# A change to a kernel

A Trainium2 kernel in Tile for eight cores. Each change is traced through the code before it is run; then its result is given, and at the end why.

## The inputs

From the reference program:

~~~python
kernel_name = 'mk_decoder_postln_d1_seqx_r4_a57417'
~~~

The reference program's inputs, by name, type and shape, before any split over the cores:

~~~text
x: bfloat16 [16, 256, 256]
ctx_1024: bfloat16 [16, 77, 256]
L0_attn_w_qkv: bfloat16 [768, 256]
L0_attn_w_out: bfloat16 [256, 256]
L0_attn_b_out: bfloat16 [256]
L0_xattn_Wq: bfloat16 [256, 256]
L0_xattn_bq: bfloat16 [256]
L0_xattn_Wk: bfloat16 [256, 256]
L0_xattn_bk: bfloat16 [256]
L0_xattn_Wv: bfloat16 [256, 256]
L0_xattn_bv: bfloat16 [256]
L0_ffn_ln1_weight: bfloat16 [256]
L0_ffn_ln1_bias: bfloat16 [256]
L0_ffn_ln2_weight: bfloat16 [256]
L0_ffn_ln2_bias: bfloat16 [256]
L0_ffn_qkv_weight: bfloat16 [384, 256]
L0_ffn_proj_weight: bfloat16 [256, 256]
L0_ffn_router_weight: bfloat16 [8, 256]
L0_ffn_moe_w1: bfloat16 [8, 256, 512]
L0_ffn_moe_w2: bfloat16 [8, 512, 256]
~~~

## The kernel

This version passes the check below.

~~~python
import numpy as np
import ml_dtypes
from concourse import mybir, bass
BF = mybir.dt.bfloat16
F32 = mybir.dt.float32
U32 = mybir.dt.uint32
AF = mybir.ActivationFunctionType
ALU = mybir.AluOpType
AX = mybir.AxisListType
EPS = 1e-5
ALL = [list(range(8))]
def input_shard_spec():
    b = ("core_a", "core_b", "hbm")
    return {"x": (b, None, None), "ctx_1024": (b, None, None)}
def _constants():
    p = np.arange(128)
    ident = np.eye(128)
    hmask = (p[:, None] // 16 == p[None, :] // 16).astype(np.float64)
    jt = np.arange(64) // 16
    kmask = np.where(p[:, None] < 64, 0.25, 1.0) * (p[:, None] // 16 % 4 == jt[None, :])
    seq = np.array([2 * (o % 8) + o // 8 for o in range(16)])
    neg = np.zeros((128, 128))
    neg[:16, :] = np.where(seq[:, None] > seq[p % 16][None, :], -1e30, 0.0)
    hot = np.zeros((128, 512))
    hot[:16, :] = np.arange(16)[:, None] == (np.arange(512)[None, :] % 16)
    cb = np.concatenate([hmask, kmask, neg, hot], 1).astype(ml_dtypes.bfloat16)
    eps = np.tile(np.array([[EPS, EPS * EPS, 1e-6, -1.0]]), (128, 1))
    iota = np.tile(np.arange(8)[None, :], (128, 1))
    cf = np.concatenate([eps, iota], 1).astype(np.float32)
    return ident.astype(ml_dtypes.bfloat16), cb, cf
def kernel(tc, ins, outs):
    nc = tc.nc
    out = outs[0]
    V, A, T, P, SP = nc.vector, nc.scalar, nc.tensor, nc.gpsimd, nc.sync
    id_np, cb_np, cf_np = _constants()
    id_d = nc.inline_tensor(id_np, name="id_tab")
    cb_d = nc.inline_tensor(cb_np, name="cb_tab")
    cf_d = nc.inline_tensor(cf_np, name="cf_tab")
    with (
        tc.sbuf_pool(name="sb", bufs=1) as sb,
        tc.sbuf_pool(name="wk", bufs=2) as wk,
        tc.psum_pool(name="ps", bufs=1) as pp,
    ):
        def psA(name, shape, dt=F32):
            return pp.tile(shape, dt, tag="A", bufs=3, name=name)
        def psH(name, shape, dt=F32):
            return pp.tile(shape, dt, tag="H", bufs=3, name=name)
        def psY(name, shape, dt=F32):
            return pp.tile(shape, dt, tag="Y", bufs=2, name=name)
        turn = [0]
        def psB(name, shape, dt=F32):
            turn[0] += 1
            return (psY if turn[0] % 5 in (2, 4) else psH)(name, shape, dt)
        t_in = sb.tile
        ident_t = t_in([128, 128], BF, name="ident")
        x_sb = t_in([128, 2, 2, 256], BF, name="x_sb")
        wkv = t_in([128, 4, 256], BF, name="wkv")
        wqq = t_in([128, 2, 256], BF, name="wqq")
        cb = t_in([128, 832], BF, name="cb")
        cf = t_in([128, 12], F32, name="cf")
        ctx = t_in([77, 2, 256], BF, name="ctx")
        wq = t_in([128, 2, 256], BF, name="wq")
        wkk = t_in([128, 2, 256], BF, name="wkk")
        wv = t_in([128, 2, 256], BF, name="wv")
        wo = t_in([128, 2, 256], BF, name="wo")
        vec = t_in([10, 128], BF, name="vec")
        brow = t_in([1, 2, 256], BF, name="brow")
        wf = t_in([128, 3, 256], BF, name="wf")
        wp = t_in([128, 2, 256], BF, name="wp")
        wr = t_in([8, 256], BF, name="wr")
        w1 = t_in([128, 8, 2, 512], BF, name="w1")
        w2 = t_in([128, 8, 4, 256], BF, name="w2")
        def rows(k):
            return ins[k].rearrange("(t p) c -> p t c", p=128)
        A.dma_start(out=ident_t[:], in_=id_d[:, :])
        SP.dma_start(out=x_sb[:, 0], in_=ins["x"][:, 0:128, :].rearrange("s p c -> p s c"))
        A.dma_start(out=wkv[:], in_=rows("L0_attn_w_qkv")[:, 2:6])
        SP.dma_start(out=x_sb[:, 1], in_=ins["x"][:, 128:256, :].rearrange("s p c -> p s c"))
        A.dma_start(out=wqq[:], in_=rows("L0_attn_w_qkv")[:, 0:2])
        SP.dma_start(out=cf[:], in_=cf_d[:, :])
        SP.dma_start(out=cb[:], in_=cb_d[:, :])
        SP.dma_start(out=wo[:], in_=rows("L0_attn_w_out"))
        SP.dma_start(out=wkk[:], in_=rows("L0_xattn_Wk"))
        SP.dma_start(out=wq[:], in_=rows("L0_xattn_Wq"))
        SP.dma_start(out=ctx[:], in_=ins["ctx_1024"].rearrange("s k c -> k s c"))
        P.dma_start(out=brow[:, 0, :], in_=ins["L0_attn_b_out"].rearrange("(o c) -> o c", o=1))
        for i, k in enumerate(["L0_xattn_bq", "L0_ffn_ln1_weight", "L0_ffn_ln1_bias", "L0_ffn_ln2_weight", "L0_ffn_ln2_bias"]):
            P.dma_start(out=vec[2 * i:2 * i + 2, :], in_=ins[k].rearrange("(t p) -> t p", p=128))
        P.dma_start(out=brow[:, 1, :], in_=ins["L0_xattn_bv"].rearrange("(o c) -> o c", o=1))
        SP.dma_start(out=wv[:], in_=rows("L0_xattn_Wv"))
        SP.dma_start(out=wf[:], in_=rows("L0_ffn_qkv_weight"))
        SP.dma_start(out=wp[:], in_=rows("L0_ffn_proj_weight"))
        SP.dma_start(out=wr[:], in_=ins["L0_ffn_router_weight"][:, :])
        for e in range(0, 8, 2):
            SP.dma_start(out=w1[:, e:e + 2], in_=ins["L0_ffn_moe_w1"][e:e + 2].rearrange("e (t p) f -> p e t f", p=128))
            SP.dma_start(out=w2[:, e:e + 2], in_=ins["L0_ffn_moe_w2"][e:e + 2].rearrange("e (t p) c -> p e t c", p=128))
        ident = ident_t[:]
        hmask = cb[:, 0:128]
        kmask = cb[:, 128:192]
        negm = cb[0:16, 192:320]
        hot = cb[0:16, 320:832]
        eps1 = cf[:, 0:1]
        eps2 = cf[:, 1:2]
        eps6 = cf[:, 2:3]
        neg1 = cf[:, 3:4]
        iota8 = cf[:, 4:12]
        A.preload_act_table_set("natural_log_exp_and_others")
        wz = t_in([128, 256], BF, name="wz")
        V.memset(wz[:], 0.5)
        onest = t_in([128, 512], BF, name="onest")
        V.memset(onest[:], 1.0)
        ones = onest[0:1, 0:128]
        mhalf = t_in([128, 8], F32, name="mhalf")
        P.memset(mhalf[:], -0.5)
        ebase = t_in([128, 8], F32, name="ebase")
        P.memset(ebase[:], float(np.e))
        identf_t = t_in([128, 128], F32, name="identf")
        P.tensor_copy(identf_t[:], ident)
        identf = identf_t[:]
        pw = psA("pw", [128, 256])
        for i in range(14):
            T.matmul(pw[:], wz[:, 0:128], wz[:], start=True, stop=True)
        nr = [t_in([128, 2, 256], BF, name=f"nr{h}") for h in range(2)]
        xr = [t_in([128, 2, 256], F32, name=f"xr{h}") for h in range(2)]
        every = [[t_in([128, 8, 256], BF, name=f"every{h}{s}") for s in range(2)] for h in range(2)]
        ev = [0]
        def evac(o, i):
            ev[0] ^= 1
            if ev[0]:
                V.tensor_copy(o, i)
            else:
                A.copy(o, i)
        with tc.collective(
            replica_groups=ALL,
            shared_outs=[t[:] for t in (*nr, *xr, *every[0], *every[1])],
            sems=9,
        ) as cc:
            xT = t_in([128, 2, 512], BF, name="xT")
            for h in range(2):
                pt = psA("pt", [128, 2, 256], BF)
                for s in range(2):
                    for kt in range(2):
                        T.transpose(pt[:, kt, s * 128:(s + 1) * 128], x_sb[:, h, s, kt * 128:(kt + 1) * 128], ident)
                evac(xT[:, :, h * 256:(h + 1) * 256], pt[:])
            wkvT = t_in([128, 2, 512], BF, name="wkvT")
            for kt in range(2):
                pt = psB("ptw", [128, 512], BF)
                for o in range(4):
                    T.transpose(pt[:, o * 128:(o + 1) * 128], wkv[:, o, kt * 128:(kt + 1) * 128], ident)
                evac(wkvT[:, kt, :], pt[:])
            wqT = t_in([128, 2, 256], BF, name="wqT")
            pt = psB("ptw", [128, 2, 256], BF)
            for kt in range(2):
                for o in range(2):
                    T.transpose(pt[:, kt, o * 128:(o + 1) * 128], wqq[:, o, kt * 128:(kt + 1) * 128], ident)
            evac(wqT[:], pt[:])
            def elu1(dst, src):
                e = wk.tile([128, 512], BF, name="elu_e", tag="elu_e")
                A.activation(e[:], src, AF.Exp, bias=neg1)
                V.scalar_tensor_tensor(dst, e[:], 1.0, src, ALU.min, ALU.max)
            k_sb = [t_in([128, 2, 256], BF, name=f"k_sb{h}") for h in range(2)]
            v_sb = [t_in([128, 2, 256], BF, name=f"v_sb{h}") for h in range(2)]
            qT = t_in([128, 2, 512], BF, name="qT")
            for h in range(2):
                pk = psB("pk", [128, 512])
                T.matmul(pk[:], ones, onest[0:1, :], start=True, stop=False, skip_group_check=True)
                for s in range(2):
                    t = (2 * h + s) * 128
                    for kt in range(2):
                        T.matmul(pk[:, s * 256:(s + 1) * 256], xT[:, kt, t:t + 128], wkvT[:, kt, 0:256], start=False, stop=kt == 1, skip_group_check=True)
                elu1(k_sb[h][:].rearrange("p s c -> p (s c)"), pk[:])
            for h in range(2):
                pvv = psA("pvv", [128, 2, 256])
                for s in range(2):
                    t = (2 * h + s) * 128
                    for kt in range(2):
                        T.matmul(pvv[:, s, :], xT[:, kt, t:t + 128], wkvT[:, kt, 256:512], start=kt == 0, stop=kt == 1)
                evac(v_sb[h][:], pvv[:])
            for h in range(2):
                pq = psB("pq", [128, 2, 256])
                T.matmul(pq[:].rearrange("p a t -> p (a t)"), ones, onest[0:1, :], start=True, stop=False, skip_group_check=True)
                for hh in range(2):
                    for kt in range(2):
                        T.matmul(pq[:, hh, :], wqT[:, kt, hh * 128:(hh + 1) * 128], xT[:, kt, h * 256:(h + 1) * 256], start=False, stop=kt == 1, skip_group_check=True)
                elu1(qT[:, h], pq[:].rearrange("p a t -> p (a t)"))
            pks = psA("pks", [128, 4, 128])
            pkv = psA("pkv", [128, 4, 128])
            for dst, rhs in ((pks, None), (pkv, v_sb)):
                for s in range(2):
                    for hh in range(2):
                        c = slice(hh * 128, (hh + 1) * 128)
                        for h in range(2):
                            r = onest[:, 0:128] if rhs is None else rhs[h][:, s, c]
                            T.matmul(dst[:, 2 * s + hh, :], k_sb[h][:, s, c], r, start=h == 0, stop=h == 1)
            ksm = t_in([128, 4, 128], BF, name="ksm")
            kvm = t_in([128, 4, 128], BF, name="kvm")
            V.tensor_tensor(ksm[:], pks[:], hmask.unsqueeze(1).to_broadcast([128, 4, 128]), ALU.mult)
            V.tensor_tensor(kvm[:], pkv[:], hmask.unsqueeze(1).to_broadcast([128, 4, 128]), ALU.mult)
            oT = t_in([128, 2, 2, 256], BF, name="oT")
            def linear(h, ps):
                pd = ps("pd", [128, 2, 2, 128])
                pn = ps("pn", [128, 2, 2, 128])
                for i, (dst, m) in enumerate(((pd, ksm), (pn, kvm))):
                    for hh in range(2):
                        for s in range(2):
                            t = (2 * hh + s) * 128
                            T.matmul(dst[:, hh, s, :], m[:, 2 * s + hh, :], qT[:, h, t:t + 128], start=True, stop=True)
                    if i == 0:
                        yield
                yield
                z = wk.tile([128, 512], F32, name="z", tag="z")
                A.activation(z[:], pd[:].rearrange("p a s t -> p (a s t)"), AF.Ln, bias=eps6)
                A.activation(z[:], z[:], AF.Exp, scale=-1.0)
                yield
                V.tensor_tensor(oT[:, h].rearrange("p a t -> p (a t)"), pn[:].rearrange("p a s t -> p (a s t)"), z[:], ALU.mult)
            woT = t_in([128, 2, 256], BF, name="woT")
            wvT = t_in([128, 2, 256], BF, name="wvT")
            def transposed(src, dst, ps):
                pt = ps("ptw", [128, 2, 256], BF)
                for kt in range(2):
                    for o in range(2):
                        T.transpose(pt[:, kt, o * 128:(o + 1) * 128], src[:, o, kt * 128:(kt + 1) * 128], ident)
                A.copy(dst[:], pt[:])
            ctxT = t_in([128, 2, 154], BF, name="ctxT")
            vT = t_in([128, 10], F32, name="vT")
            vTb = t_in([128, 10], BF, name="vTb")
            mth = t_in([128, 2, 256], BF, name="mth")
            mtl = t_in([128, 2, 256], BF, name="mtl")
            vvh = t_in([128, 2], BF, name="vvh")
            vvl = t_in([128, 2], BF, name="vvl")
            gh = t_in([128, 2, 154], BF, name="gh")
            gl = t_in([128, 2, 154], BF, name="gl")
            vrh = t_in([1, 154], BF, name="vrh")
            vrl = t_in([1, 154], BF, name="vrl")
            def key_prep():
                transposed(wo, woT, psY)
                pt = psH("ptw", [128, 2, 2, 78], BF)
                for kt in range(2):
                    for s in range(2):
                        T.transpose(pt[:, kt, s, 0:77], ctx[:, s, kt * 128:(kt + 1) * 128], ident[0:77, 0:77])
                V.tensor_copy(ctxT[:].rearrange("p a (s k) -> p a s k", s=2), pt[:, :, :, 0:77])
                pt = psH("ptw", [128, 10], BF)
                T.transpose(pt[:], vec[:, :], ident[0:10, 0:10])
                V.tensor_copy(vTb[:], pt[:])
                V.tensor_copy(vT[:], pt[:])
                yield
                pm = psH("pm", [128, 2, 256])
                for ct in range(2):
                    for d in range(2):
                        T.matmul(pm[:, ct, :], wkk[:, d, ct * 128:(ct + 1) * 128], wq[:, d, :], start=d == 0, stop=d == 1)
                yield
                A.copy(mth[:], pm[:])
                yield
                V.tensor_tensor(mtl[:], pm[:], mth[:], ALU.subtract)
                yield
                puv = psH("puv", [128, 2])
                for ct in range(2):
                    for d in range(2):
                        T.matmul(puv[:, ct:ct + 1], wkk[:, d, ct * 128:(ct + 1) * 128], vTb[:, d:d + 1], start=d == 0, stop=d == 1)
                pg = psH("pg", [128, 2, 154])
                for ct in range(2):
                    n = 0
                    for w in (mth, mtl):
                        for c2 in range(2):
                            T.matmul(pg[:, ct, :], w[:, c2, ct * 128:(ct + 1) * 128], ctxT[:, c2, :], start=n == 0, stop=n == 3)
                            n += 1
                yield
                V.tensor_copy(vvh[:], puv[:])
                V.tensor_tensor(vvl[:], puv[:], vvh[:], ALU.subtract)
                yield
                A.copy(gh[:], pg[:])
                yield
                V.tensor_tensor(gl[:], pg[:], gh[:], ALU.subtract)
                yield
                pr = psH("pr", [1, 154])
                n = 0
                for w in (vvh, vvl):
                    for c2 in range(2):
                        T.matmul(pr[:], w[:, c2:c2 + 1], ctxT[:, c2, :], start=n == 0, stop=n == 3)
                        n += 1
                yield
                A.copy(vrh[:], pr[:])
                V.tensor_tensor(vrl[:], pr[:], vrh[:], ALU.subtract)
            def moments(srcs, nm):
                n = len(srcs)
                st = wk.tile([128, n, 6], F32, name="st" + nm, tag="st", bufs=4)
                mv = wk.tile([128, n, 2], F32, name="mv" + nm, tag="mv", bufs=6)
                for i, src in enumerate(srcs):
                    V.bn_stats(st[:, i, :], src)
                for i in range(n):
                    V.bn_aggr(mv[:, i, :], st[:, i, :])
                return mv
            def neg_mr(mv, r, nm):
                nb = wk.tile([128, 2, 1], F32, name="nb" + nm, tag="nb", bufs=4)
                V.scalar_tensor_tensor(nb[:], mv[:, :, 0:1], -1.0, r, ALU.mult, ALU.mult)
                return nb
            x2f = t_in([128, 2, 2, 256], F32, name="x2f")
            ns = [t_in([128, 2, 256], BF, name=f"ns{h}") for h in range(2)]
            xs = [t_in([128, 2, 256], F32, name=f"xs{h}") for h in range(2)]
            vh = t_in([77, 2, 256], BF, name="vh")
            vl = t_in([77, 2, 256], BF, name="vl")
            def value_prep():
                transposed(wv, wvT, psH)
                yield
                pv = psY("pv", [77, 2, 256])
                for s in range(2):
                    for c2 in range(2):
                        T.matmul(pv[:, s, :], ctxT[:, c2, s * 77:(s + 1) * 77], wvT[:, c2, :], start=c2 == 0, stop=False)
                    T.matmul(pv[:, s, :], onest[0:1, 0:77], brow[:, 1, :], start=False, stop=True)
                A.copy(vh[:], pv[:])
                yield
                V.tensor_tensor(vl[:], pv[:], vh[:], ALU.subtract)
            def send(h):
                cc.remote_dma_broadcast_einops(nr[h][:], ns[h][:], remote_sem=cc.sems[2 * h], rearrange="R (b S) t c -> S (R b) t c")
                cc.remote_dma_broadcast_einops(xr[h][:], xs[h][:], remote_sem=cc.sems[2 * h + 1], rearrange="R (b S) t c -> S (R b) t c")
                cc.wait_inc(cc.sems[2 * h], 16, acquire=[nr[h][:]])
                cc.wait_inc(cc.sems[2 * h + 1], 16, acquire=[xr[h][:]])
            def stage2(h, ps):
                py = [ps("py", [128, 256]) for s in range(2)]
                for s in range(2):
                    T.matmul(py[s][:], ident, x_sb[:, h, s, :], start=True, stop=False)
                    T.matmul(py[s][:], ones, brow[:, 0, :], start=False, stop=False)
                    for hh in range(2):
                        T.matmul(py[s][:], oT[:, h, hh, s * 128:(s + 1) * 128], woT[:, hh, :], start=False, stop=hh == 1)
                yield
                mv = moments([py[0][:], py[1][:]], "1")
                yield
                r = wk.tile([128, 2, 1], F32, name="r1", tag="r1")
                A.activation(r[:], mv[:, :, 1:2], AF.Ln, bias=eps1)
                A.activation(r[:], r[:], AF.Exp, scale=-0.5)
                yield
                nb = neg_mr(mv, r[:], "1")
                yield
                V.tensor_scalar(x2f[:, h, 0, :], py[0][:], mv[:, 0, 0:1], r[:, 0], ALU.subtract, ALU.mult)
                A.activation(x2f[:, h, 1, :], py[1][:], AF.Identity, bias=nb[:, 1], scale=r[:, 1])
                yield
                px = ps("px", [128, 2, 2, 128])
                for s in range(2):
                    for kt in range(2):
                        T.transpose(px[:, s, kt, :], x2f[:, h, s, kt * 128:(kt + 1) * 128], identf)
                yield
                xh = wk.tile([128, 2, 2, 128], BF, name="xh", tag="xh")
                xl = wk.tile([128, 2, 2, 128], BF, name="xl", tag="xl")
                A.copy(xh[:], px[:])
                yield
                V.tensor_tensor(xl[:], px[:], xh[:], ALU.subtract)
                yield
                pc = ps("pc", [128, 2, 80])
                for s in range(2):
                    k = slice(s * 77, (s + 1) * 77)
                    for a, g in ((xh, gh), (xh, gl)):
                        for kt in range(2):
                            T.matmul(pc[:, s, 0:77], a[:, s, kt, :], g[:, kt, k], start=g is gh and kt == 0, stop=False)
                    T.matmul(pc[:, s, 0:77], ones, vrh[:, k], start=False, stop=False)
                    T.matmul(pc[:, s, 0:77], ones, vrl[:, k], start=False, stop=False)
                    for kt in range(2):
                        T.matmul(pc[:, s, 0:77], xl[:, s, kt, :], gh[:, kt, k], start=False, stop=kt == 1)
                yield
                nmx = wk.tile([128, 2], F32, name="nmx", tag="nmx")
                V.tensor_reduce(nmx[:], pc[:, :, 0:77], AX.X, ALU.max, negate=True)
                yield
                pe = wk.tile([128, 2, 77], BF, name="pe", tag="pe")
                sm = wk.tile([128, 2], F32, name="sm", tag="sm")
                for s in range(2):
                    A.activation(pe[:, s, :], pc[:, s, 0:77], AF.Exp, bias=nmx[:, s:s + 1], accum_out=sm[:, s:s + 1])
                yield
                rs = wk.tile([128, 2], F32, name="rsm", tag="rsm")
                V.reciprocal(rs[:], sm[:])
                yield
                ppt = ps("ppt", [77, 2, 128], BF)
                for s in range(2):
                    T.transpose(ppt[:, s, :], pe[:, s, :], ident)
                yield
                pT = wk.tile([77, 2, 128], BF, name="pT", tag="pT")
                V.tensor_copy(pT[:], ppt[:])
                yield
                po = ps("po", [128, 2, 256])
                for s in range(2):
                    T.matmul(po[:, s, :], pT[:, s, :], vh[:, s, :], start=True, stop=False)
                    T.matmul(po[:, s, :], pT[:, s, :], vl[:, s, :], start=False, stop=True)
                yield
                y2 = wk.tile([128, 2, 256], F32, name="y2", tag="y2")
                for s in range(2):
                    V.scalar_tensor_tensor(y2[:, s, :], po[:, s, :], rs[:, s:s + 1], x2f[:, h, s, :], ALU.mult, ALU.add)
                yield
                mv = moments([y2[:, 0, :], y2[:, 1, :]], "2")
                yield
                r = wk.tile([128, 4, 1], F32, name="r2", tag="r2")
                A.activation(r[:, 0:2], mv[:, :, 1:2], AF.Ln, bias=eps1)
                A.activation(r[:, 2:4], mv[:, :, 1:2], AF.Ln, bias=eps2, scale=1.0 + EPS)
                A.activation(r[:], r[:], AF.Exp, scale=-0.5)
                yield
                for s in range(2):
                    V.tensor_scalar(ns[h][:, s, :], y2[:, s, :], mv[:, s, 0:1], r[:, 2 + s], ALU.subtract, ALU.mult)
                for s in range(2):
                    P.tensor_scalar(xs[h][:, s, :], y2[:, s, :], mv[:, s, 0:1], r[:, s], ALU.subtract, ALU.mult)
                yield
                send(h)
            wqf = t_in([128, 2, 256], BF, name="wqf")
            wkvp = t_in([128, 2, 576], BF, name="wkvp")
            wpp = t_in([128, 2, 256], BF, name="wpp")
            wpT = t_in([64, 4, 256], BF, name="wpT")
            wrT = t_in([128, 2, 8], F32, name="wrT")
            def third_prep():
                for kt in range(2):
                    pt = psY("ptw", [128, 384], BF)
                    for o in range(3):
                        T.transpose(pt[:, o * 128:(o + 1) * 128], wf[:, o, kt * 128:(kt + 1) * 128], ident)
                    for ih in range(2):
                        A.mul(
                            wqf[:, kt, ih * 128:(ih + 1) * 128].rearrange("p (i j d) -> p i j d", i=2, j=4),
                            pt[:, 0:256].rearrange("p (j ih i d) -> p ih i j d", j=4, ih=2, i=2)[:, ih],
                            0.25,
                        )
                    diag = wkvp[:, kt, :].rearrange("p (j x) -> p j x", x=144)[:, :, 0:128].rearrange("p j (a y) -> p j a y", a=2)[:, :, :, 0:16]
                    A.copy(diag, pt[:, 256:384].rearrange("p (a j d) -> p j a d", a=2, j=4))
                    if kt:
                        yield
                pt = psY("ptw", [64, 4, 256], BF)
                for i in range(4):
                    for o in range(2):
                        T.transpose(pt[:, i, o * 128:(o + 1) * 128], wpp[:, o, i * 64:(i + 1) * 64], ident)
                A.copy(wpT[:], pt[:])
                yield
                pt = psY("ptw", [128, 2, 8], BF)
                for kt in range(2):
                    T.transpose(pt[:, kt, :], wr[:, kt * 128:(kt + 1) * 128], ident[0:8, 0:8])
                V.tensor_copy(wrT[:], pt[:])
            P.memset(wkvp[:], 0.0)
            for o in range(2):
                P.tensor_copy(wpp[:, o, :].rearrange("p (i j d) -> p j i d", i=4, j=4), wp[:, o, :].rearrange("p (j i d) -> p j i d", j=4, i=4))
            l2T = [t_in([128, 2, 256], BF, name=f"l2T{h}") for h in range(2)]
            acc = [t_in([128, 2, 256], F32, name=f"acc{h}") for h in range(2)]
            gw = [t_in([128, 2, 8], F32, name=f"gw{h}") for h in range(2)]
            def pow_rstd(mv, nm):
                n = mv.shape[1]
                ve = wk.tile([128, n, 1], F32, name="ve" + nm, tag="ve" + nm)
                r = wk.tile([128, n, 1], F32, name="r" + nm, tag="r" + nm)
                V.tensor_scalar(ve[:], mv[:, :, 1:2], EPS, None, ALU.add)
                P.tensor_tensor(r[:], ve[:], mhalf[:, 0:n].unsqueeze(2), ALU.pow)
                return r
            def act_rstd(mv, nm):
                r = wk.tile([128, 1, 1], F32, name="ra" + nm, tag="ra" + nm)
                A.activation(r[:], mv[:, :, 1:2], AF.Ln, bias=eps1)
                A.activation(r[:], r[:], AF.Exp, scale=-0.5)
                return r
            def attn(h):
                p1 = psH if h else psA
                tT = wk.tile([128, 2, 256], BF, name="tT", tag="tT")
                pts = []
                for kt in range(2):
                    pt = p1("pnt", [128, 256], BF)
                    for sl in range(2):
                        T.transpose(pt[:, sl * 128:(sl + 1) * 128], nr[h][:, sl, kt * 128:(kt + 1) * 128], ident)
                    pts.append(pt)
                yield
                for kt in range(2):
                    o = tT[:, kt, :].rearrange("p (b l r) -> p l r b", b=16, l=2)
                    i = pts[kt][:].rearrange("p (l r b) -> p l r b", l=2, r=8)
                    w, b = vT[:, 2 + kt:3 + kt], vT[:, 4 + kt:5 + kt]
                    if kt or h:
                        A.activation(o, i, AF.Identity, bias=b, scale=w)
                    else:
                        V.tensor_scalar(o, i, w, b, ALU.mult, ALU.add)
                yield
                pk = [p1("pk3", [128, 2, 256]) for u in range(2)]
                pq = [psY("pq3", [128, 2, 128]) for u in range(2)]
                for u in range(2):
                    for ih in range(2):
                        for kt in range(2):
                            T.matmul(pq[u][:, ih, :], wqf[:, kt, ih * 128:(ih + 1) * 128], tT[:, kt, u * 128:(u + 1) * 128], start=kt == 0, stop=kt == 1)
                for j in range(4):
                    for kt in range(2):
                        T.matmul(pk[j // 2][:, j % 2, :], wkvp[:, kt, j * 128:(j + 1) * 128], tT[:, kt, :], start=kt == 0, stop=kt == 1)
                yield
                q3 = wk.tile([64, 16, 2, 2, 16], BF, name="q3", tag="q3")
                for u in range(2):
                    for il in range(2):
                        o = q3[:, 8 * u:8 * u + 8, :, il, :].rearrange("p b a s -> p a b s")
                        i = pq[u][64 * il:64 * il + 64].rearrange("p a (b s) -> p a b s", b=8)
                        A.copy(o, i)
                yield
                kv = wk.tile([128, 16, 4, 16], BF, name="kv", tag="kv")
                for u in range(2):
                    o = kv[:, :, 2 * u:2 * u + 2, :].rearrange("p b j t -> p j b t")
                    i = pk[u][:].rearrange("p j (b t) -> p j b t", b=16)
                    if u or h:
                        A.copy(o, i)
                    else:
                        V.tensor_copy(o, i)
                yield
                pS = p1("pS", [128, 512])
                T.matmul(pS[:], negm, hot, start=True, stop=False, skip_group_check=True)
                for b in range(16):
                    lhs = q3[:, b].rearrange("p a l s -> p (a l s)")
                    pb = 64 * (b // 2 % 2)
                    cg = 64 * (b // 4 * 2 + b % 2)
                    T.matmul(pS[pb:pb + 64, cg:cg + 64], lhs, kv[0:64, b].rearrange("p j t -> p (j t)"), start=False, stop=True, skip_group_check=True)
                yield
                pV = psY("pV", [128, 8, 64], BF)
                for g in range(8):
                    T.transpose(pV[:, g, :], kv[64:128, 2 * g:2 * g + 2].rearrange("p b j t -> p (b j t)"), ident[64:128, 64:128])
                vb = wk.tile([128, 8, 64], BF, name="vb", tag="vb")
                A.copy(vb[:], pV[:])
                yield
                S3 = pS[:].rearrange("p (g t) -> p g t", t=16)
                mx = wk.tile([128, 32], F32, name="mx", tag="mx")
                V.tensor_reduce(mx[:], S3, AX.X, ALU.max)
                yield
                sd = wk.tile([128, 512], F32, name="sd", tag="sd")
                V.tensor_tensor(sd[:].rearrange("p (g t) -> p g t", t=16), S3, mx[:].unsqueeze(2).to_broadcast([128, 32, 16]), ALU.subtract)
                yield
                se = wk.tile([128, 512], BF, name="se", tag="se")
                se3 = se[:].rearrange("p (g t) -> p g t", t=16)
                A.activation(se[:], sd[:], AF.Exp)
                yield
                ssum = wk.tile([128, 32], F32, name="ssum", tag="ssum")
                V.tensor_reduce(ssum[:], se3, AX.X, ALU.add)
                V.reciprocal(ssum[:], ssum[:])
                yield
                pb3 = wk.tile([128, 512], BF, name="pb3", tag="pb3")
                V.tensor_tensor(pb3[:].rearrange("p (g t) -> p g t", t=16), se3, ssum[:].unsqueeze(2).to_broadcast([128, 32, 16]), ALU.mult)
                yield
                pT3 = wk.tile([128, 512], BF, name="pT3", tag="pT3")
                for u in range(2):
                    pP = psA("pP", [128, 256], BF)
                    for g in range(2):
                        c = (2 * u + g) * 128
                        T.transpose(pP[:, g * 128:(g + 1) * 128], pb3[:, c:c + 128], ident)
                    if u:
                        A.copy(pT3[:, 256:512], pP[:])
                    else:
                        V.tensor_copy(pT3[:, 0:256], pP[:])
                yield
                aT = wk.tile([64, 4, 16, 16], BF, name="aT", tag="aT")
                for r in range(2):
                    pO = psA("pO", [64, 8, 64])
                    rr = slice(64 * r, 64 * r + 64)
                    for g in range(8):
                        T.matmul(pO[:, g, :], vb[rr, g, :], pT3[rr, g * 64:(g + 1) * 64], start=True, stop=True)
                    src = pO[:].rearrange("p g (i s) -> p i s g", i=4)
                    dst = aT[:].rearrange("p i s (g r) -> p r i s g", r=2)[:, r]
                    if r:
                        A.copy(dst, src)
                    else:
                        V.tensor_copy(dst, src)
                yield
                mvs, rr2, n2s, l2fs, pls, hids = [], [], [], [], [], []
                pfs = [psA("pf", [128, 256]) for sl in range(2)]
                for sl in range(2):
                    for i in range(4):
                        lhs = aT[:, i, sl * 8:(sl + 1) * 8, :].rearrange("p s b -> p (s b)")
                        T.matmul(pfs[sl][:], lhs, wpT[:, i, :], start=i == 0, stop=i == 3)
                def hidden(sl):
                    hid = wk.tile([128, 256], F32, name="hid", tag="hid", bufs=3)
                    V.tensor_tensor(hid[:], pfs[sl][:], xr[h][:, sl, :], ALU.add)
                    hids.append(hid)
                def stats(sl):
                    mv = moments([hids[sl][:]], "3")
                    rr2.append(pow_rstd(mv, "3") if h or sl else act_rstd(mv, "3"))
                    P.tensor_tensor(acc[h][:, sl, :], hids[sl][:], xr[h][:, sl, :], ALU.add)
                    mvs.append(mv)
                def normed(sl):
                    n2 = wk.tile([128, 256], F32, name="n2", tag="n2")
                    V.tensor_scalar(n2[:], hids[sl][:], mvs[sl][:, 0, 0:1], rr2[sl][:, 0], ALU.subtract, ALU.mult)
                    pl = [psA("pl", [128, 128]) for kt in range(2)]
                    for kt in range(2):
                        T.transpose(pl[kt][:], n2[:, kt * 128:(kt + 1) * 128], identf)
                    return pl
                hidden(0)
                stats(0)
                yield
                hidden(1)
                yield
                for sl in range(2):
                    pl = normed(sl)
                    yield
                    if sl == 0:
                        stats(1)
                        yield
                    c = slice(sl * 128, (sl + 1) * 128)
                    l2f = wk.tile([128, 2, 128], F32, name="l2f", tag="l2f")
                    for kt in range(2):
                        w, b = vT[:, 6 + kt:7 + kt], vT[:, 8 + kt:9 + kt]
                        if kt:
                            A.activation(l2T[h][:, kt, c], pl[kt][:], AF.Identity, bias=b, scale=w)
                        else:
                            V.tensor_scalar(l2T[h][:, kt, c], pl[kt][:], w, b, ALU.mult, ALU.add)
                    yield
                    for kt in range(2):
                        w, b = vT[:, 6 + kt:7 + kt], vT[:, 8 + kt:9 + kt]
                        V.tensor_scalar(l2f[:, kt, :], pl[kt][:], w, b, ALU.mult, ALU.add)
                    yield
                    pr = psA("prr", [128, 8])
                    for kt in range(2):
                        T.matmul(pr[:], l2f[:, kt, :], wrT[:, kt, :], start=kt == 0, stop=kt == 1)
                    lg = wk.tile([128, 8], F32, name="lg", tag="lg")
                    V.tensor_copy(lg[:], pr[:])
                    m8 = wk.tile([128, 8], F32, name="m8", tag="m8")
                    i8 = wk.tile([128, 8], U32, name="i8", tag="i8")
                    V.max_with_indices(m8[:], i8[:], lg[:])
                    yield
                    ge = wk.tile([128, 8], F32, name="ge", tag="ge")
                    gd = wk.tile([128, 8], F32, name="gd", tag="gd")
                    gs = wk.tile([128, 1], F32, name="gs", tag="gs")
                    V.tensor_scalar(ge[:], m8[:], m8[:, 0:1], None, ALU.subtract)
                    A.activation(ge[:], ge[:], AF.Tanh, scale=0.5)
                    V.tensor_scalar(gd[:], ge[:], -1.0, 1.0, ALU.mult, ALU.add)
                    V.reciprocal(gd[:], gd[:])
                    V.scalar_tensor_tensor(ge[:], ge[:], 1.0, gd[:], ALU.add, ALU.mult)
                    V.tensor_reduce(gs[:], ge[:], AX.X, ALU.add)
                    V.reciprocal(gs[:], gs[:])
                    f2 = wk.tile([128, 2], F32, name="f2", tag="f2")
                    V.tensor_copy(f2[:], i8[:, 0:2])
                    V.tensor_scalar(ge[:, 0:2], ge[:, 0:2], gs[:], None, ALU.mult)
                    g1 = wk.tile([128, 8], F32, name="g1", tag="g1")
                    V.tensor_scalar(g1[:], iota8, f2[:, 0:1], ge[:, 0:1], ALU.is_equal, ALU.mult)
                    V.tensor_scalar(gw[h][:, sl, :], iota8, f2[:, 1:2], ge[:, 1:2], ALU.is_equal, ALU.mult)
                    V.tensor_tensor(gw[h][:, sl, :], gw[h][:, sl, :], g1[:], ALU.add)
                    yield
            def moe_up(h, sl, e):
                c = slice(sl * 128, (sl + 1) * 128)
                ph = psH("ph", [128, 4, 128])
                for ft in range(4):
                    for kt in range(2):
                        T.matmul(ph[:, ft, :], w1[:, e, kt, ft * 128:(ft + 1) * 128], l2T[h][:, kt, c], start=kt == 0, stop=kt == 1)
                hs = wk.tile([128, 4, 128], BF, name="hs", tag="hs", bufs=7)
                A.activation(hs[:], ph[:], AF.Gelu_apprx_tanh)
                return hs
            def moe_down(h, sl, e, hs, spare=False):
                py = (psH if spare else psY)("pyy", [128, 256])
                for ft in range(4):
                    T.matmul(py[:], hs[:, ft, :], w2[:, e, ft, :], start=ft == 0, stop=ft == 3)
                V.scalar_tensor_tensor(acc[h][:, sl, :], py[:], gw[h][:, sl, e:e + 1], acc[h][:, sl, :], ALU.mult, ALU.add)
            def finish(h, sl):
                fo = t_in([128, 256], BF, name=f"fo{h}{sl}")
                mv = moments([acc[h][:, sl, :]], "4")
                last = h == 1 and sl == 1
                r = act_rstd(mv, "4") if last else pow_rstd(mv, "4")
                V.tensor_scalar(fo[:], acc[h][:, sl, :], mv[:, 0, 0:1], r[:, 0], ALU.subtract, ALU.mult)
                ev_t = every[h][sl]
                k = 4 + 2 * h + sl
                view = out.rearrange("(R l) (q b r) c -> l q R b (r c)", l=2, q=2, r=8)[sl, h]
                parts = [(slice(0, 64), cc.sems[k], SP), (slice(64, 128), cc.sems[8], A)] if last else [(slice(0, 128), cc.sems[k], SP)]
                for c, sem, _ in parts:
                    cc.remote_dma_broadcast_einops(ev_t[c], fo[c], remote_sem=sem, repeat="R p c -> S p R c")
                for c, sem, eng in parts:
                    cc.wait_inc(sem, 16, acquire=[ev_t[c]])
                    eng.dma_start(out=view[c.start // 16:c.stop // 16], in_=ev_t[c].rearrange("p r c -> p (r c)"))
            warm = []
            def fill(n, src=None):
                for i in range(n):
                    T.matmul(warm[-1][:], wz[:, 0:128], (wz[:] if src is None else src), start=True, stop=True)
            E = mybir.EngineType
            L, G = attn(0), attn(1)
            F, S = stage2(0, psA), stage2(1, psH)
            K, W, X = key_prep(), value_prep(), third_prep()
            n0, n1 = linear(0, psA), linear(1, psY)
            def go(*gs):
                for g in gs:
                    next(g, None)
            def lead(n=1):
                go(*[L] * n)
            def lag(n=1):
                go(*[G] * n)
            units = [(h, sl, e) for h in range(2) for sl in range(2) for e in range(8)]
            with tc.manual_schedule(engines={E.PE, E.Activation, E.DVE}):
                go(K, n0, K, n0, n0)
                go(n1, n0, K)
                go(n1, W, n1)
                go(F, K, K, W)
                go(F, F, K)
                go(F, F, n1)
                go(K, K)
                go(W)
                go(F, K, S, F, F, K)
                go(F, S)
                warm.append(psY("pwe", [128, 256]))
                fill(4)
                go(F, F, S, S)
                go(F, F, F)
                fill(2)
                go(S)
                go(F, F)
                go(S, X, F)
                go(S, F, S)
                go(F, F)
                go(S, X, X)
                warm.append(psH("pwf", [128, 256]))
                fill(2)
                go(S, S, S)
                fill(2, ns[0][:, 1, :])
                go(L, L)
                go(S, S, X)
                go(L, L)
                go(S, S, S, S)
                go(L)
                go(S, S)
                go(L, L, L)
                fill(5)
                go(L, G, L, G)
                fill(5)
                go(L, G, L, G)
                fill(2)
                go(L, G)
                fill(2)
                go(L)
                fill(2)
                go(L)
                A.preload_act_table_set("gelu_apprx_tanh_and_others")
                fill(8)
                go(L, L)
                fill(2)
                go(L, L)
                live = [(units[0], moe_up(*units[0]))]
                live.append((units[1], moe_up(*units[1])))
            with tc.manual_schedule(engines={E.PE}):
                with tc.high_priority(offset=300):
                    lead(2)
                live.append((units[2], moe_up(*units[2])))
                with tc.high_priority(offset=300):
                    lead(2)
                live.append((units[3], moe_up(*units[3])))
                plan = [3, 1, 1, 1, 0, 1, 1, 1, 1, 2, 1] + [1] * 30
                def step(i, u):
                    if u is not None:
                        live.append((u, moe_up(*u)))
                        if u == units[-1]:
                            A.preload_act_table_set("natural_log_exp_and_others")
                    lead(1)
                    (h, sl, e), hs = live.pop(0)
                    moe_down(h, sl, e, hs, u is None and e in (5, 7))
                    if e == 7:
                        finish(h, sl)
                    lag(plan[i])
                for i, u in enumerate(units[4:-1]):
                    step(i, u)
            with tc.manual_schedule(engines={E.PE, E.Activation}):
                for i, u in enumerate([units[-1]] + [None] * 4):
                    step(27 + i, u)
~~~

## The check

Each version is built for the chip and then run in the instruction-level simulator with its race detector on. The run must end, and the outputs must be finite and agree with the reference within bounds. A version can fail by a data race, a semaphore race, a deadlock, NaN or inf, wrong values, a read of memory that it has not written, or a refusal by the build. The simulator fills memory that was never written with NaN and refuses most reads of bytes that still belong to an earlier tile. Tile gives a tile its slot at its first write; tiles of one tag take their slots in the order in which the code first writes them, while other ready work may be reordered; a deadlock over slots is found when the kernel is built.

## Change 1, to the kernel above

~~~diff
--- before.py
+++ after.py
@@ -281,6 +281,7 @@
                 yield
                 A.copy(vrh[:], pr[:])
                 V.tensor_tensor(vrl[:], pr[:], vrh[:], ALU.subtract)
+            warm = []
             def moments(srcs, nm):
                 n = len(srcs)
                 st = wk.tile([128, n, 6], F32, name="st" + nm, tag="st", bufs=4)
@@ -307,6 +308,7 @@
                     for c2 in range(2):
                         T.matmul(pv[:, s, :], ctxT[:, c2, s * 77:(s + 1) * 77], wvT[:, c2, :], start=c2 == 0, stop=False)
                     T.matmul(pv[:, s, :], onest[0:1, 0:77], brow[:, 1, :], start=False, stop=True)
+                yield
                 A.copy(vh[:], pv[:])
                 yield
                 V.tensor_tensor(vl[:], pv[:], vh[:], ALU.subtract)
@@ -320,6 +322,10 @@
                 for s in range(2):
                     T.matmul(py[s][:], ident, x_sb[:, h, s, :], start=True, stop=False)
                     T.matmul(py[s][:], ones, brow[:, 0, :], start=False, stop=False)
+                if h == 0:
+                    warm.append(psY("pwe", [128, 256]))
+                    fill(1)
+                for s in range(2):
                     for hh in range(2):
                         T.matmul(py[s][:], oT[:, h, hh, s * 128:(s + 1) * 128], woT[:, hh, :], start=False, stop=hh == 1)
                 yield
@@ -647,7 +653,6 @@
                 for c, sem, eng in parts:
                     cc.wait_inc(sem, 16, acquire=[ev_t[c]])
                     eng.dma_start(out=view[c.start // 16:c.stop // 16], in_=ev_t[c].rearrange("p r c -> p (r c)"))
-            warm = []
             def fill(n, src=None):
                 for i in range(n):
                     T.matmul(warm[-1][:], wz[:, 0:128], (wz[:] if src is None else src), start=True, stop=True)
@@ -670,48 +675,47 @@
                 go(n1, W, n1)
                 go(F, K, K, W)
                 go(F, F, K)
+                fill(4)
                 go(F, F, n1)
                 go(K, K)
-                go(W)
-                go(F, K, S, F, F, K)
+                go(F, W, W, K, F, F, K)
+                fill(3)
                 go(F, S)
-                warm.append(psY("pwe", [128, 256]))
-                fill(4)
-                go(F, F, S, S)
-                go(F, F, F)
+                go(F, F, X, X, S)
+                go(F, F, F, S, S)
                 fill(2)
-                go(S)
-                go(F, F)
+                go(F, S, F)
                 go(S, X, F)
                 go(S, F, S)
-                go(F, F)
-                go(S, X, X)
+                go(S, F, F)
                 warm.append(psH("pwf", [128, 256]))
+                go(S, S, X)
+                fill(6)
+                go(L, L)
+                go(S, S, S)
                 fill(2)
-                go(S, S, S)
-                fill(2, ns[0][:, 1, :])
+                go(L, L, L)
+                go(S, S)
+                fill(2)
+                go(L, L, L, L)
+                go(S)
+                fill(4)
+                go(L, S)
+                fill(8)
+                go(L, S, S)
+                fill(6)
                 go(L, L)
-                go(S, S, X)
-                go(L, L)
-                go(S, S, S, S)
-                go(L)
-                go(S, S)
-                go(L, L, L)
-                fill(5)
-                go(L, G, L, G)
-                fill(5)
-                go(L, G, L, G)
                 fill(2)
                 go(L, G)
-                fill(2)
-                go(L)
-                fill(2)
-                go(L)
+                fill(3)
+                go(L, G)
                 A.preload_act_table_set("gelu_apprx_tanh_and_others")
-                fill(8)
+                fill(3)
+                go(G)
                 go(L, L)
                 fill(2)
                 go(L, L)
+                go(G)
                 live = [(units[0], moe_up(*units[0]))]
                 live.append((units[1], moe_up(*units[1])))
             with tc.manual_schedule(engines={E.PE}):
@@ -721,7 +725,7 @@
                 with tc.high_priority(offset=300):
                     lead(2)
                 live.append((units[3], moe_up(*units[3])))
-                plan = [3, 1, 1, 1, 0, 1, 1, 1, 1, 2, 1] + [1] * 30
+                plan = [2, 2, 1, 1, 0, 1, 1, 1, 1, 1, 2, 2] + [1] * 30
                 def step(i, u):
                     if u is not None:
                         live.append((u, moe_up(*u)))
~~~

### Trace

1. Hunks in order.
- `warm = []` moves above `moments`; its old place is deleted.
- `value_prep` gains a `yield` between the `pv` matmuls (tag Y, 2 slots) and `A.copy(vh[:], pv[:])`.
- `stage2` splits its matmul loop; for `h == 0` it allocates `pwe` (tag Y) and calls `fill(1)` between the two halves.
- The manual order changes: `pwe` fills earlier, X earlier, `pwf` (tag H, 3 slots) later, more L steps before the end of S, and four G steps instead of five.
- `plan` becomes `[2, 2, 1, 1, 0, 1, 1, 1, 1, 1, 2, 2]`.

2. Names. `fill` is defined below `stage2`, but `stage2` is a generator whose body first runs in `go(F, K, K, W)`, after the definition. `warm` is appended to before `fill(1)` indexes `warm[-1]`. Closed.

3. Generator counts, since a missing step would leave a buffer unwritten.
- K: 2 + 1 + 2 + 1 + 2 + 2 = 10, ending with `vrl`, before the ninth F step (`pc`) reads it.
- W now has four steps and is called 1 + 1 + 2 = 4 times, so `vl` is written before F15 (`po`).
- n0 gets 3 + 1; n1 gets 1 + 2 + 1, so `oT[:, 1]` is written before S1.
- F and S each reach 20, so both `send` calls happen.
- X runs three real steps; the fourth call returns None.
- L makes 2+3+4+1+1+2+1+1+2+2 = 19 steps before `moe_up(units[0])`, and step 19 is the one that writes `l2T[0]` for sl 0.

4. Accumulation across the split loop. `py[0]` and `py[1]` are both open, with a `start=True` matmul into `pwe` in between. Does a start clear another group's bits? The Trainium skill's PSUM page says a first matmul clears the bits of its own 2 KiB bank over the quadrants it writes. Each PSUM tile is padded to a bank and 3 + 3 + 2 slots fill the eight banks, so `py[0]`, `py[1]` and `pwe` lie in three banks. The later `start=False` matmuls add onto set bits. The sums are unchanged.

5. Tag Y around `pwe`. First writes run: n1 `pd`, n1 `pn`, `pwe`, `pv`, then X's tiles. `pwe` in F1 needs the slot of `pd`, whose last reader is the Ln in n1-3. On ScalarE that Ln stands behind W1's `A.copy` of `wvT`, whose transposes precede F1 on TensorE. No cycle.

6. `pv` in W2 is the sharper case: `pwe` stays live until the `fill(2)` after `go(F, F, F, S, S)`, so `pv` must wait for `pn`, freed by n1-4 on VectorE. Can VectorE reach n1-4 while TensorE stands at W2?
- VectorE ahead of it: K4 (`mtl`), F2 moments, K6 (`vvh`, `vvl`), F4, F5. Their TensorE inputs are `pm`, `py` and `puv`, all issued before W2.
- ScalarE must do F3 meanwhile. The old W2 had `A.copy(vh[:], pv[:])` right there, which would have stood ahead of F3 and closed a cycle: copy waits for `pv`, `pv` for n1-4, n1-4 for F5, F5 for F3.
- The new `yield` moves that copy to W3, in `go(F, W, W, K, F, F, K)`, after F5 and K7 on ScalarE. K7 reads `pg`, written in K5 before W2.
So `pn` is freed and TensorE goes on. The suspicion of a deadlock closes at the added `yield`.

7. X with one Y slot. `pv` is freed by W4's `vl` subtraction. X1 kt 0 takes the slot; kt 1 waits for the two `A.mul` and the diagonal copy of kt 0, queued on ScalarE behind F11. F11 depends on F10 and on `pc` from F9, all earlier. X2's `wpT` tile waits for kt 1's copy. Each wait points backwards. X3 (`wrT`) comes in `go(S, X, F)`, after the last use of `pwe`.

8. Tag H. K5's `puv`, `pg` need `pm` freed by K4, queued before. `pr` is freed by K10, before S1's `py` pair. S6's `px` takes the third slot; S9's `pc` follows S8. `pwf` is first written at `fill(6)` after S11, when only `pc` may still be held, and `pc` has been read. S13 and S15 use the remaining two slots. G1 writes two `pnt`: `pwf` plus two is three. G3's two `pk3` need both `pnt` freed, done by the two G2 activations on ScalarE (for h = 1 both go there), queued before G3. These stand behind L15's `act_rstd`, whose `pf` matmuls precede G3. No cycle.

9. Only four G steps now precede the first `moe_up`, so G's `pk3` pair may still be held. Does `ph` get a slot? After the last `fill(2)`, `pwf` is free: `ph` of unit 0 can take it, and unit 1 at worst waits for gelu 0, which ScalarE runs after G4's `q3` copies. Those read `pq3`, already issued. At worst, units 2, 3 and 4 pass through the same slot one after another. At `plan[0] = 2`, G5's `A.copy(o, i)` frees `pk3` before G6's `pS`; the copies need nothing from later TensorE work. `hs` has 7 slots for at most 5 live tiles. `pq3` freed both Y slots in G4, before the first `moe_down`.

10. `plan`. With 4 G steps done, entries 0 to 11 sum to 15, giving 19, equal to the old 5 + 13 + 1. G19 writes `l2T[1]` for sl 0; its first reader is units[16] at i = 12. Entries 12 to 19 bring G to 27, past G24, before units[24] at i = 20. Unit 16 is popped at i = 16, with 23 steps done, and `gw` is complete at G22. The order of write and read holds.

11. Remote waits. L1 on TensorE and L2 on VectorE now precede S12 and later steps, so these engines may stand still until `nr[0]` arrives from every core. Each core's `send(0)` is F20, ahead of L1, and needs no L step nor any S step past S9. G1 needs `send(1)`, which is S20 in `go(L, S, S)`, before `go(L, G)`; L1 to L11 need only the first exchange. No core waits on another in a ring. Semaphore indices and counts are untouched.

12. ScalarE table sets. Ln and Exp of S18 and of L15 come before `A.preload_act_table_set("gelu_apprx_tanh_and_others")`, as does G2's Identity. The late Exp of G10 falls after it in both versions; the Trainium skill says the back end puts a load before each activation that needs one, so values are safe.

13. Other pools. Fills read only `wz`, set by `V.memset`. The `wk` tags shared by F and S, or by L and G, have at least two slots, with L ahead of G throughout. Tag A: L1 follows F16, which frees `po`; `pnt`, `pk3` and `pS` each follow their predecessor's reader.

14. Weighing. The riskiest new access is `pv`'s wait for `pn` while `pwe` holds the other Y slot; the `yield` before `A.copy(vh[:], pv[:])` lets ScalarE finish F3 and so frees it. The second risk, `ph` beside the held `pk3` pair, closes with the slot left by `pwf`. No fault was found; the forecast is that the version passes.

Verdict before the run: it passes the check (chance of passing: 87 in 100).

### Result

The version passed the check.

## Why change 1 passed

A near version read memory that it had not written, or went out of bounds:

~~~text
concourse.bass_interp.WorkerFailure: Worker process crashed during simulation: 1 (exit code 1), 2 (exit code 1), 3 (exit code 1), 4 (exit code 1), 5 (exit code 1), 6 (exit code 1), 7 (exit code 1), 8 (exit code 1)
Worker 1 raised RuntimeError: Attempt to read data for sbuf tensor l2T1_326 (id: 78) accessed memory that's uninitialized
(The other workers' errors are in this exception's `raised`, and on stderr.)
~~~

From that version to this one:

~~~diff
--- before.py
+++ after.py
@@ -726,5 +726,5 @@
                     lead(2)
                 live.append((units[3], moe_up(*units[3])))
-                plan = [1, 2, 1, 1, 1, 0, 1, 1, 1, 2, 1, 1] + [1] * 30
+                plan = [2, 2, 1, 1, 0, 1, 1, 1, 1, 1, 2, 2] + [1] * 30
                 def step(i, u):
                     if u is not None:
~~~

The place where it could break most easily is the order in which `l2T[1]` is written and read. `moe_up(*units[16])`, the first unit with h = 1, is issued at `step(12, ...)`, before that step's own `lag(plan[12])`. `attn(1)` writes `l2T[1]` for sl 0 only on its 19th step. The manual block now makes four G steps, so `plan[0:12]` must supply 15. The first twelve entries of `plan = [2, 2, 1, 1, 0, 1, 1, 1, 1, 1, 2, 2] + [1] * 30` sum to exactly 15, with none to spare.

The near version differs only in that line. Its `[1, 2, 1, 1, 1, 0, 1, 1, 1, 2, 1, 1]` sums to 13, so G has made 17 steps when unit 16 is issued. The message, "sbuf tensor l2T1_326" uninitialized, names that buffer. The reader is the matmul of `moe_up`, the only code that reads `l2T`: units 16 and 17 are both issued before step 19, which falls inside `step(13, ...)`, after unit 17's `moe_up`.

The rule comes from the code and the message: a generator's write exists only once `next` has reached it, and a read issued earlier has no writer to wait for. The kernel before the change was protected by five manual G steps plus 14 from its plan.

On a chip. No chip run of this version is shown, and a pass in the simulator leaves that open.

The trace in hindsight. Step 10 decided it, with step 3's generator counts: "4 G steps done, entries 0 to 11 sum to 15, giving 19" recounts right, as do 27 steps before units[24] and 23 before unit 16 is popped. Step 14 ranked `pv` and `ph` as the riskiest and left this zero-margin count out.

One false step: 8, "K5's `puv`, `pg` need `pm` freed by K4". At most one of them can take `pm`'s slot; with three H slots, the `vec` transpose's slot, already read by the `vT` copy, is free for `puv`. The conclusion stands.

The pass settles at the build the slot doubts of steps 5 to 9, and in the simulator the remote order of step 11. That the old position of `A.copy(vh[:], pv[:])` would deadlock here is not run.

To carry over. When a change moves generator steps between a manual schedule and a per-step plan list, add up the steps made before each consumer is issued and compare with the step that writes its input, noting where the margin is zero.
